# A change to a kernel

A Trainium2 kernel in raw Bass. Each change is traced through the code before it is run; then its result is given, and at the end why.

## The inputs

From the reference program:

~~~python
kernel_name = 'mk_gnn_resnorm_d2_gnn_r8_f34a00'
~~~

The reference program's inputs, by name, type and shape:

~~~text
x: float32 [3125, 1024]
src: int32 [50000]
dst: int32 [50000]
L0_gnn_W: float32 [1024, 1024]
L0_gnn_att_src: float32 [4, 256]
L0_gnn_att_dst: float32 [4, 256]
L0_gnn_bias: float32 [1024]
L1_gnn_rms_w: float32 [1024]
L1_gnn_W_down: float32 [1024, 256]
L1_gnn_Wl: float32 [256, 256]
L1_gnn_Wr: float32 [256, 256]
L1_gnn_att: float32 [4, 64]
L1_gnn_W_up: float32 [256, 1024]
~~~

## The kernel

This version passes the check below. Parts that the changes do not touch are left out, as marked.

~~~python
import concourse.bass as bass
from concourse import mybir
from contextlib import ExitStack
F32 = mybir.dt.float32
I32 = mybir.dt.int32
BF16 = mybir.dt.bfloat16
ALU = mybir.AluOpType
ACT = mybir.ActivationFunctionType
AX = mybir.AxisListType
P = 128
N, E, D, H, C = 3125, 50000, 1024, 4, 256
HID = 256
HD = HID // H
KD = D // P
KH = HID // P
NT = -(-N // P)
NP = NT * P
N_LAST = N - (NT - 1) * P
NC = -(-E // P)
NCF = E // P
E_LAST = E - NCF * P
NB = 4
U = 4
LOWT = BF16
WN = 64
NW = -(-N // WN)
NWP = 2 * NT
T = -(-(NC + NW - 1) // (2 * U)) * 2 * U
MISS = 4096.0
TB = T // NB
NG = T // U
NGC = -(-NC // U)
RINGC = 64
# ... lines 34 to 40 stand in the diff
BIG = 1e30
SLOPE = 0.2
LN_EPS = 1e-5
RMS_EPS = 1e-6
DEN_EPS = 1e-16
POOL_HEADS = 3
PARTS = 3
W9 = 2 * H + 1
XLW = HID + H
XRW = HID + 2 * H
ACC1 = HID + W9
def wait(eng, sem, value):
    if not isinstance(value, int) or value > 0:
        eng.wait_ge(sem, value)
class Chain:
    def __init__(self, eng, sem, per=0, base=0):
        self.eng, self.sem, self.per, self.base, self.k = eng, sem, per, base, 0
    def tile(self, t):
        assert self.k == (self.per if self.k else 0) or not self.per
        self.base, self.k = t * self.per, 0
    def __call__(self, ins):
        ins.then_inc(self.sem, 1)
        self.k += 1
        self.eng.wait_ge(self.sem, self.base + self.k)
def pipelined(eng, n, stages, ahead=4, ring=2, unroll=1):
    last = n + max(lag for lag, _ in stages)
# ... lines 67 to 76 left out
    if count:
        with eng.Fori(0, count) as i:
# ... lines 79 to 83 left out
def bc(ap, shape):
    return ap.to_broadcast(shape)
class StepTiles:
    def __init__(self, eng, dtab, name, steps=U, tiles=NT):
        self.eng, self.dtab, self.steps, self.tiles = eng, dtab, steps, tiles
        self.regs = [eng.alloc_register(f"{name}_d{j}") for j in range(steps)]
    def load(self, g):
        self.eng.reg_load(self.regs, self.dtab[0:1, bass.ds(g * self.steps, self.steps)])
        return [self.eng.snap(r, min_val=0, max_val=self.tiles - 1) for r in self.regs]
class PoolGather:
# ... lines 94 to 96 left out
    def wait(self, sem, value):
        if isinstance(value, int) and value <= 0:
            return
        self.pool.wait_ge(sem, value)
        self.pool.reg_alu(self.bound, self.bound, self.rows - 1, ALU.min)
    def rows_of(self, out, table, idx):
        return self.pool.indirect_dma_start(out, None, table, bass.IndirectOffsetOnAxis(ap=idx, axis=0),
                                            bounds_check=self.bound, oob_is_err=False)
ROW = E // 125
EC = -(-E // P)
# ... lines 107 to 109 left out
def order_edges(nc, sem, psum, dst, src, dst_t, src_t, bound, load_weights, arena,
                constants):
    assert KEY_BLOCKS * KEYS == E and ROW * 125 == E
    with ExitStack() as ph:
        def sb(name, shape, dt=F32):
            return ph.enter_context(nc.sbuf_tensor("order_" + name, shape, dt))
# ... lines 116 to 121 left out
        pair = sb("pair", [P, 2, EC], I32)
# ... lines 123 to 136 left out
        with nc.Block() as block:
            @block.gpsimd
            def _(pool):
                nc.gpsimd.memset(near[:], NO_DST).then_inc(s_pad, 1)
                nc.gpsimd.memset(one[:], 1.0).then_inc(s_pad, 1)
                nc.gpsimd.memset(pair[:], NO_DST).then_inc(s_pad, 1)
# ... lines 143 to 146 left out
                with pool.If_ne(unordered, 0):
# ... lines 148 to 155 left out
                    with pool.Fori(0, EC) as c:
                        nc.gpsimd.tensor_copy(place[:], rank_i[:, bass.ds(c, 1)]).then_inc(s_used, 1)
                        nc.gpsimd.tensor_copy(moved[:], pair[:, :, bass.ds(c, 1)].rearrange("p k a -> p (k a)"))\
                          .then_inc(s_used, 1)
                        scatter.wait(s_used, c * 2 + KEY_BLOCKS + 3)
                        for k, table in enumerate((dst_t, src_t)):
# ... lines 162 to 167 left out
            def _(sp):
# ... lines 169 to 179 left out
                with sp.If_ne(unordered, 0):
                    for k, v in enumerate((dst, src)):
                        sp.dma_start(pair[0:P - 1, k, :], v[0:(P - 1) * EC].rearrange("(p c) -> p c", c=EC))\
                          .then_inc(s_ld, 16)
                        sp.dma_start(pair[P - 1:P, k, 0:E_TAIL], v[(P - 1) * EC:E].rearrange("(a k) -> a k", a=1))\
                          .then_inc(s_ld, 16)
                    for b in range(KEY_BLOCKS):
                        wait(sp, s_used, b)
                        sp.dma_start(block_i[:], dst[b * KEYS:(b + 1) * KEYS].partition_broadcast(P))\
# ... lines 189 to 195 left out
            def _(dve):
# ... lines 197 to 206 left out
                with dve.If_ne(unordered, 0):
                    dve.wait_ge(s_ld, 16 * (N_CHECKED + 4))
                    dve.wait_ge(s_pad, 7)
                    link(nc.vector.tensor_copy(dst_key[:], pair[:, 0, :]))
                    link(nc.vector.tensor_scalar(dst_key[:], dst_key[:], float(KEYS), None, ALU.mult))
                    link(nc.vector.memset(rank[:], 0.0))
                    for b in range(KEY_BLOCKS):
# ... lines 214 to 223 left out
                        with dve.Fori(0, EC) as c:
# ... lines 225 to 235 left out
def gnn_kernel(nc, x, src, dst, w0, att_s, att_d, bias, rms_w, w_down, wl, wr, att1, w_up, out):
    dst_t = nc.dram_tensor("dst_ordered", (E,), I32, kind="Internal").ap()
    src_t = nc.dram_tensor("src_ordered", (E,), I32, kind="Internal").ap()
    edge_t = nc.dram_tensor("edge_table", (T, 4 * P), F32, kind="Internal").ap()
    local_t = nc.dram_tensor("local_dst", (T, P), BF16, kind="Internal").ap()
    low_t = nc.dram_tensor("src_low", (T, P), BF16, kind="Internal").ap()
# ... lines 242 to 247 left out
    def sem(name):
        return top.enter_context(nc.semaphore(name))
# ... lines 250 to 253 left out
    with top:
        def keep(name, shape, dt=F32):
            return top.enter_context(nc.sbuf_tensor(name, shape, dt))
        ident = keep("ident", [P, P])
        iotar = keep("iotar", [P, P])
        pidx = keep("pidx", [P, 1])
        ldst = keep("ldst", [P, T])
        wdst = keep("wdst", [P, T])
        isrc = keep("isrc", [P, T], I32)
        csrc = keep("csrc", [P, T], I32)
        isfirst = keep("isfirst", [P, T])
        tabs = keep("tabs", [P, T], I32)
# ... lines 266 to 270 left out
        any_f = keep("any_f", [H, T])
        any_b = keep("any_b", [H, T])
        w9 = keep("w9", [P, T, W9])
        nt0 = keep("nt0", [P, NT, PARTS, 2 * H], BF16)
        as0 = keep("as0", [P, NT, PARTS, H], BF16)
        chi = keep("chi", [P, NPICK, U])
# ... lines 277 to 281 left out
        ga = front.enter_context(nc.sbuf_tensor("ga", [P, NGC * U, H], F32))
        xT_all = acc[:].rearrange("p t (k n) -> p t k n", k=KD)
        bound = nc.gpsimd.alloc_register("row_bound")
        psum = top.enter_context(nc.psum_tensor("banks", [P, 8, 512], F32))
# ... lines 286 to 290 left out
        def fetch_sources(pool, turns):
            gather = PoolGather(pool, N, bound)
            for p in turns:
                if p >= 2:
                    gather.wait(s_ga[p % 2], 64 * (p // 2))
                    q = FETCHED[p - 2]
                    gather.wait(s_fetched, q)
                    nc.gpsimd.memset(tick[:, q:q + 1], 0).then_inc(s_fetched, 2 if q + 1 in PICKED else 1)
                if p < len(FETCHED):
                    for c in range(FETCHED[p] * U, (FETCHED[p] + 1) * U):
                        gather.rows_of(ga[:, c, :], as_t, csrc[:, c:c + 1]).then_inc(s_ga[p % 2], 16)
            return gather
        with ExitStack() as ph:
            def sb(name, shape, dt=F32):
                return ph.enter_context(nc.sbuf_tensor(name, shape, dt))
# ... lines 306 to 333 left out
            iotf = zacc[0:1].rearrange("p t n -> p (t n)")[:, 0:T]
# ... lines 335 to 386 left out
            s_low = setup_sem("s_low")
            s_lowst = setup_sem("s_lowst")
            def load_weights(sp):
                sp.dma_start(atts, att_s.rearrange("h c -> (h c)").partition_broadcast(P)).then_inc(s_att, 16)
                sp.dma_start(attd, att_d.rearrange("h c -> (h c)").partition_broadcast(P)).then_inc(s_att, 16)
# ... lines 392 to 402 left out
            def constants(pool):
# ... lines 404 to 419 left out
                nc.gpsimd.tensor_copy(iotar[:], ioti[:, 0:P]).then_inc(s_iota, 1)
                nc.gpsimd.iota(ioti[:, P:P + 1], pattern=[[0, 1]], base=0, channel_multiplier=1).then_inc(s_iota, 1)
                pool.wait_ge(s_iota, 7)
                nc.gpsimd.tensor_copy(pidx[:], ioti[:, P:P + 1]).then_inc(s_iota, 1)
                nc.gpsimd.memset(ones, 1.0).then_inc(s_iota, 1)
                nc.gpsimd.iota(ioty, pattern=[[1, T]], base=0, channel_multiplier=0).then_inc(s_iota, 1)
# ... lines 426 to 436 left out
            def in_turn(tile, pair, middle, late):
                for t in range(2 * LED):
                    tile(t)
                for p in range(NPAIR):
# ... lines 441 to 444 left out
                    pair(p)
# ... lines 446 to 448 left out
            with nc.Block() as block:
                @block.gpsimd
                def _(pool):
                    gather = PoolGather(pool, T, bound)
# ... lines 453 to 461 left out
                def _(sp):
# ... lines 463 to 488 left out
                    sp.wait_ge(s_low, 1)
                    sp.dma_start(low_t.rearrange("(b p) n -> p b n", b=NB), low16).then_inc(s_lowst, 16)
# ... lines 491 to 493 left out
                    with nc.allow_non_contiguous_dma(reason="four words a node"):
                        for i, tiles in enumerate((slice(0, HALF), slice(HALF, NT))):
# ... lines 496 to 502 left out
                def _(act):
# ... lines 504 to 522 left out
                    nc.scalar.activation(ldst[:], psum[:, 4, 0:T], ACT.Copy).then_inc(s_tq, 1)
                    nc.scalar.activation(wdst[:], psum[:, 7, 0:T], ACT.Copy).then_inc(s_tq, 1)
                    act.wait_ge(s_tp, 2)
                    nc.scalar.activation(any_f[:], psum[0:H, 4, 0:T], ACT.Copy)
                    nc.scalar.activation(any_b[:], psum[0:H, 5, 0:T], ACT.Copy)
                @block.tensor
                def _(pe):
# ... lines 530 to 553 left out
                    def sources():
                        pe.wait_ge(s_ci, 1)
                        pe.wait_ge(s_low, 1)
# ... lines 557 to 578 left out
                    for i, rows in enumerate((lrow, sv0, fv, wrow)):
# ... lines 580 to 584 left out
                    for i, v in enumerate((af, ab)):
# ... lines 586 to 592 left out
                def _(dve):
# ... lines 594 to 601 left out
                    for k in range(KD):
# ... lines 603 to 608 left out
                        for i, att in enumerate((atts, attd)):
# ... lines 610 to 617 left out
                    nc.vector.tensor_copy(mark0[:], pidx[:]).then_inc(s_wa, 1)
# ... lines 619 to 633 left out
                    link(nc.vector.tensor_copy(hi_i, low))
                    link(nc.vector.tensor_copy(hi, hi_i))
                    link(nc.vector.scalar_tensor_tensor(out=low, in0=hi, scalar=float(P), in1=ct[:, :, 0, :],
                                                        op0=ALU.mult, op1=ALU.is_gt))
                    link(nc.vector.tensor_tensor(hi, hi, low, ALU.subtract))
                    nc.vector.scalar_tensor_tensor(out=low16, in0=hi, scalar=-float(P), in1=ct[:, :, 0, :],
                                                   op0=ALU.mult, op1=ALU.add).then_inc(s_low, 1)
                    link(nc.vector.scalar_tensor_tensor(out=dneg[:], in0=ci[:], scalar=float(WN), in1=step128[:],
                                                        op0=ALU.mult, op1=ALU.subtract))
                    link(nc.vector.tensor_scalar(di[:], dneg[:], -1.0 / WN, None, ALU.mult))
                    link(nc.vector.tensor_scalar_min(dcl[:], di[:], float(NW - 1)))
                    link(nc.vector.tensor_scalar(over[:], dcl[:], 0.5, None, ALU.mult))
                    link(nc.vector.tensor_copy(halfi[:], over[:]))
                    link(nc.vector.tensor_copy(half[:], halfi[:]))
                    link(nc.vector.scalar_tensor_tensor(out=over[:], in0=half[:], scalar=2.0, in1=dcl[:],
                                                        op0=ALU.mult, op1=ALU.is_gt))
                    link(nc.vector.tensor_tensor(half[:], half[:], over[:], ALU.subtract))
                    link(nc.vector.scalar_tensor_tensor(out=toff[:], in0=half[:], scalar=-2.0, in1=dcl[:],
                                                        op0=ALU.mult, op1=ALU.add))
# ... lines 653 to 660 stand in the diff
                    for b in range(NB):
                        nc.vector.tensor_scalar(wrow[:, b, :], st[:, b, 1, :], dneg[:, b:b + 1], None, ALU.add)
                        nc.vector.tensor_scalar(lrow[:, b, :], st[:, b, 1, :], toff[:, b:b + 1], None, ALU.add)
                    link(nc.vector.tensor_copy(mark1[:], pidx[:]))
                    nc.vector.tensor_copy(lrow16, lrow).then_inc(s_l16, 1)
                    link(nc.vector.tensor_scalar(val, wrow, 0.0, None, ALU.is_ge))
                    link(nc.vector.scalar_tensor_tensor(out=val, in0=wrow, scalar=float(WN), in1=val,
                                                        op0=ALU.is_lt, op1=ALU.mult))
                    nc.vector.tensor_scalar(pen[:], val, BIG, -BIG, ALU.mult, ALU.add)
                    nc.vector.tensor_tensor(fv, st[:, :, 2, :], val, ALU.mult)
                    link(nc.vector.tensor_tensor(lv, st[:, :, 3, :], val, ALU.mult))
                    nc.vector.tensor_scalar(rs_f[:], fv, -BIG, None, ALU.mult)
                    link(nc.vector.tensor_scalar(val, val, -MISS, MISS, ALU.mult, ALU.add))
                    nc.vector.tensor_copy(sv0[:, :, 0:1], st[:, :, 0, 0:1])
                    link(nc.vector.tensor_tensor(sv0[:, :, 1:P], st[:, :, 0, 1:P], val[:, :, 1:P], ALU.add))
                    link(nc.vector.tensor_scalar(rs_b[:], lv, -BIG, None, ALU.mult))
                    for b in range(NB):
                        nc.vector.tensor_tensor_scan(lead_f[:, b, :], rs_f[:, b, :], rs_f[:, b, :], 0.0, ALU.min, ALU.min)
                        last = nc.vector.tensor_tensor_scan(val[:, b, ::-1], rs_b[:, b, ::-1], rs_b[:, b, ::-1], 0.0,
                                                            ALU.min, ALU.min)
                    link(last)
                    nc.vector.tensor_copy(af[:], bc(lead_f[:, :, P - 1:P], [TB, NB, H]))
                    nc.vector.tensor_copy(ab[:], bc(val[:, :, 0:1], [TB, NB, H])).then_inc(s_lw, 1)
# ... lines 684 to 699 left out
                    nc.vector.tensor_copy(isrc[:], psum[:, 5, 0:T]).then_inc(s_tq, 1)
                    nc.vector.tensor_copy(isfirst[:], psum[:, 6, 0:T]).then_inc(s_tq, 1)
                    dve.wait_ge(s_tp, 2)
                    nc.vector.tensor_copy(wtab, psum[0:1, 7, 0:T])
                    nc.vector.scalar_tensor_tensor(out=ctab, in0=psum[0:1, 7, 0:T], scalar=-1.0, in1=iotf,
                                                   op0=ALU.mult, op1=ALU.add)
                    nc.vector.tensor_copy(dtab, psum[0:1, 6, 0:T])
        scan = ScanSems(sem)
        s_clr = sem("rows_cleared")
        s_zero = sem("sums_cleared")
        s_r = [[sem(f"p2_r{i}_{j}") for j in range(U)] for i in range(3)]
        rows = w_sb[:].rearrange("p (g j) n -> p g j n", g=2)
        with ExitStack() as ph:
            def sb(name, shape, dt=F32):
                return ph.enter_context(nc.sbuf_tensor(name, shape, dt))
            xp_st = sb("xp_st", [P, 2, D])
            bias_bc = sb("bias_bc", [P, D])
            lt = sb("lt_bc", [P, GU, U, P], BF16)
            onehot_t = sb("onehot_t", [P, 2, U, P], BF16)
# ... lines 719 to 729 stand in the diff
                             for i in range(4))
            assert NB == 4 and KEPT + 8 < NU and GU * NU == NG
            s_bias = sem("p1_bias")
            s_xe = sem("p1_xe")
            s_xs = [sem(f"p1_xs{i}") for i in range(2)]
            s_lt = [sem(f"p1_lt{i}") for i in range(GU)]
            s_low = [sem(f"p1_low{i}") for i in range(2)]
            s_ot = sem("p1_ot")
            s_pg = sem("p1_pg")
            s_at = sem("p1_at")
            s_es = sem("p1_es")
            s_lg = sem("p1_lg")
            s_hl = sem("p1_onehot_low")
            s_hp = sem("p1_looked_up")
            s_hm = sem("p1_chosen")
            s_hd = sem("p1_picked")
            s_vd = sem("scan_v")
            s_ts = sem("scan_self")
            s_wv = sem("scan_wv")
            s_ws = sem("scan_ws")
            nc.clear_and_free_semaphores(setup_sems)
# ... lines 751 to 760 stand in the diff
                def _(pool):
                    fetch_sources(pool, range(EARLY, len(FETCHED) + 2))
                @block.sync
                def _(sp):
                    sp.dma_start(bias_bc[:], bias.partition_broadcast(P)).then_inc(s_bias, 16)
                    def store_xp(u, s, m):
                        sp.wait_ge(s_xe, u + 1)
                        sp.dma_start(xp_t[bass.ds(u * P, P), :], xp_st[:, s, :]).then_inc(s_xs[s], 16)
# ... lines 769 to 788 stand in the diff
                        nc.scalar.activation(sums, bc(pidx[:], [P, sums.shape[1]]), ACT.Copy, scale=0.0)
                    clear(zacc[:].rearrange("p t n -> p (t n)"))
                    act.wait_ge(s_xp, NU)
                    for t in [*range(KEPT), *range(KEPT + 8, NU)]:
                        clear(acc[:, t, :])
                    for b in range(NB):
                        act.wait_ge(s_ts, b + 1)
                        nc.scalar.activation(sv[:, b].rearrange("p h e -> p (h e)"), psum[0:TB, 4 + b, :], ACT.Copy)\
                            .then_inc(scan["sv"], 1)
                    def exponentials(b):
                        act.wait_ge(scan["m"], b + 1)
                        nc.scalar.activation(v[:, b], v[:, b], ACT.Exp)
                        nc.scalar.activation(sv[:, b], sv[:, b], ACT.Exp).then_inc(scan["e"], 1)
                    def take_weights(b):
                        act.wait_ge(scan["t4"], b + 1)
                        nc.scalar.activation(w9[:, b * TB:(b + 1) * TB, 0:H].rearrange("p t h -> p h t"),
                                             psum[:, 4 + 2 * (b % 2), 0:H * TB].rearrange("p (h t) -> p h t", h=H),
                                             ACT.Copy).then_inc(s_wv, 1)
                    exponentials(0)
                    exponentials(1)
                    exponentials(2)
                    take_weights(0)
                    exponentials(3)
                    for b in range(1, NB):
                        take_weights(b)
                    for i in range(4):
                        clear(acc[:, KEPT + i, :])
                @block.tensor
                def _(pe):
                    tiles = StepTiles(pe, dtab, "p1")
                    def look_up(g, i, s):
                        ds = tiles.load(g)
                        pe.wait_ge(s_ot, g + 1)
                        wait(pe, s_at, g - 1)
                        for j in range(U):
                            last = nc.tensor.matmul(
# ... lines 825 to 836 stand in the diff
                        if k0 == 0:
                            wait(pe, s_xe, u - 1)
                        for k in range(k0, k1):
                            for i in range(2):
                                last = nc.tensor.matmul(
                                    psum[:, 2 * r + i], xT_all[:, u, k, :],
                                    w_sb[:, k, i * 512:(i + 1) * 512], start=(k == 0), stop=(k == KD - 1))
                        if k1 == KD:
                            last.then_inc(s_xp, 1)
                    for k in range(FIRST_K, KD):
                        for i in range(2):
                            last = nc.tensor.matmul(psum[:, i], xT_all[:, 0, k, :], w_sb[:, k, i * 512:(i + 1) * 512],
                                                    start=False, stop=(k == KD - 1))
                    last.then_inc(s_xp, 1)
                    SLICES = ((0, 2), (2, 4), (4, 6), (6, 7), (7, 8))
# ... lines 852 to 859 stand in the diff
                    products(23, 1, 0, 2)
                    pe.wait_ge(s_lg, NG)
                    for b in range(NB):
                        for h in range(H):
                            last = nc.tensor.transpose(psum[0:TB, 4 + b, h * P:(h + 1) * P],
                                                       w9[:, b * TB:(b + 1) * TB, h], ident[:])
                        last.then_inc(scan["t1"], 1)
                    products(23, 1, 2, 3)
                    for b in range(NB):
                        pe.wait_ge(s_vd, b + 1)
                        for h in range(H):
                            last = nc.tensor.transpose(psum[0:TB, 4 + b, h * P:(h + 1) * P],
                                                       w9[:, b * TB:(b + 1) * TB, H + h], ident[:])
                        last.then_inc(s_ts, 1)
                    products(23, 1, 3, 6)
                    pe.wait_ge(scan["f1"], 1)
                    pe.wait_ge(scan["sv"], NB)
                    for b in range(NB):
# ... lines 878 to 882 left out
                    for b in range(NB):
                        nc.tensor.transpose(psum[0:TB, 6, b * H:(b + 1) * H], cf[:, b * TB:(b + 1) * TB], ident[0:H, 0:H])
                        last = nc.tensor.transpose(psum[0:TB, 6, (NB + b) * H:(NB + b + 1) * H],
                                                   cb[:, b * TB + 1:(b + 1) * TB + 1], ident[0:H, 0:H])
# ... lines 887 to 907 left out
                def _(dve):
                    nc.vector.tensor_copy(w9[:, :, 2 * H], isfirst[:])
                    chunks = StepTiles(dve, ctab, "p1_c", U, NGC * U)
                    last_group = dve.alloc_register("p1_last")
                    group_of = dve.alloc_register("p1_last_bounded")
                    def onehots(g, i, s, m):
                        dve.wait_ge(s_lt[i], 16 * m + 16)
                        wait(dve, s_pg, g - 1)
                        nc.vector.tensor_scalar(onehot_t[:, s].rearrange("p j e -> p (j e)"),
                                                lt[:, i].rearrange("p j e -> p (j e)"), pidx[:], None,
                                                ALU.is_equal).then_inc(s_ot, 1)
                    def reduce(g, i, s):
                        dve.wait_ge(s_pg, g + 1)
                        pv = psum[:, 4 + s, 0:U * PARTS * 2 * H].rearrange("p (j k n) -> p j n k", k=PARTS, n=2 * H)
                        nc.vector.tensor_reduce(out=at_dst[:, i], in_=pv, op=ALU.add, axis=AX.X).then_inc(s_at, 1)
                    def logits(g, i, s, picks):
                        cs = chunks.load(g)
                        dve.reg_alu(last_group, chunks.regs[U - 1], 2, ALU.logical_shift_right)
                        dve.reg_alu(group_of, last_group, 0, ALU.max)
                        dve.wait_ge(s_at, g + 1)
                        wait(dve, s_hd, picks)
                        dve.wait_ge(s_fetched, dve.snap(group_of, min_val=0, max_val=NGC - 1) + 1)
                        for j in range(U):
                            last = nc.vector.tensor_tensor(esum[:, s, j], at_dst[:, i, j, 0:H],
                                                           ga[:, bass.ds(cs[j], 1), :].rearrange("p a n -> p (a n)"), ALU.add)
                        last.then_inc(s_es, 1)
                        nc.vector.tensor_copy(w9[:, bass.ds(g * U, U), H:2 * H], at_dst[:, i, :, H:2 * H])
# ... lines 935 to 958 stand in the diff
                            dve.wait_ge(s_bias, 16)
                        dve.wait_ge(s_xp, u + 1)
                        wait(dve, s_xs[r], 16 * m)
                        nc.vector.tensor_tensor(xp_st[:, r], psum[:, 2 * r:2 * r + 2].rearrange("p a b -> p (a b)"),
                                                bias_bc[:], ALU.add).then_inc(s_xe, 1)
                    def turn(u, r, i, static, first=False, last=False):
                        g = GU * u + i
                        if not last:
                            onehots(g, i, (GU * r + i) % 2, u)
                        if not (first and g < 1) and not (last and i > 0):
# ... lines 969 to 975 stand in the diff
                    def unit(u, r, static):
# ... lines 977 to 1004 stand in the diff
                                                bc(pen[:, b, :].unsqueeze(1), [TB, H, P]), ALU.add).then_inc(s_vd, 1)
                    for b in range(NB):
                        dve.wait_ge(s_vd, b + 1)
                        for h in range(H):
                            nc.vector.tensor_tensor_scan(fw[:, b, h, :], rs_f[:, b, :], v[:, b, h, :], -BIG, ALU.add, ALU.max)
                            last = nc.vector.tensor_tensor_scan(bw[:, b, h, ::-1], rs_b[:, b, ::-1], v[:, b, h, ::-1], -BIG,
                                                                ALU.add, ALU.max)
                    last.then_inc(scan["f1"], 1)
                    dve.wait_ge(scan["t2"], 1)
                    nc.vector.tensor_tensor_scan(cf[:, 1:T + 1], any_f[:], psum[0:H, 4, 0:T], -BIG, ALU.add, ALU.max)
                    nc.vector.tensor_tensor_scan(cb[:, T - 1::-1], any_b[:, ::-1], psum[0:H, 5, T - 1::-1], -BIG,
                                                 ALU.add, ALU.max).then_inc(scan["c"], 1)
                    dve.wait_ge(scan["f1"], 1)
                    dve.wait_ge(scan["sv"], NB)
                    for b in range(NB):
                        last = nc.vector.tensor_tensor(fw[:, b], fw[:, b], bw[:, b], ALU.max)
                    link(last)
                    for b in range(NB):
# ... lines 1023 to 1034 left out
                    def shift(b, done):
                        dve.wait_ge(scan["chain"], done)
                        nc.vector.tensor_tensor(v[:, b], v[:, b], fw[:, b], ALU.subtract)
                        nc.vector.tensor_tensor(sv[:, b], sv[:, b], fw[:, b], ALU.subtract).then_inc(scan["m"], 1)
                    def first_weights(b):
                        dve.wait_ge(scan["t4"], b + 1)
                        nc.vector.tensor_tensor(w9[:, b * TB:(b + 1) * TB, H:2 * H].rearrange("p t h -> p h t"),
                                                psum[:, 5 + 2 * (b % 2), 0:H * TB].rearrange("p (h t) -> p h t", h=H),
                                                bc(isfirst[:, b * TB:(b + 1) * TB].unsqueeze(1), [P, H, TB]), ALU.mult)\
# ... lines 1044 to 1062 left out
        with ExitStack() as ph:
            def sb(name, shape, dt=F32):
                return ph.enter_context(nc.sbuf_tensor(name, shape, dt))
# ... lines 1066 to 1074 left out
            with nc.Block() as block:
                @block.gpsimd
                def _(pool):
                    nc.gpsimd.memset(acc[:, NU:NT, :], 0.0).then_inc(s_zero, 1)
# ... lines 1079 to 1081 left out
                    for i in range(T):
# ... lines 1083 to 1119 left out
                def _(dve):
                    tiles = StepTiles(dve, wtab, "p2", U, NW)
                    def group(g, s, m, build=True, add=True):
                        if add:
                            ds = tiles.load(g - 1)
                        if isinstance(g, int) and g == 1:
                            dve.wait_ge(s_zero, 1)
                        for j in range(U):
# ... lines 1128 to 1135 left out
                            if build and j == 0:
                                wait(dve, s_mm, (g - 1) * U)
                                wait(dve, s_pa, (g - 1) * U)
                                nc.vector.tensor_tensor(
                                    onehot[:, s], bc(iotar[:, 0:WN].unsqueeze(1), [P, U, WN]),
                                    bc(wdst[:, bass.ds(g * U, U)].unsqueeze(2), [P, U, WN]), ALU.is_equal).then_inc(s_o, 1)
                                if isinstance(g, int) and g == 0:
# ... lines 1143 to 1145 left out
                    pipelined(dve, NG, [(0, lambda g, s, m: group(g, s, m, True, not (isinstance(g, int) and g == 0)))], unroll=2)
# ... lines 1147 to 1152 left out
        with ExitStack() as ph:
            def sb(name, shape, dt=F32):
                return ph.enter_context(nc.sbuf_tensor(name, shape, dt))
# ... lines 1156 to 1195 left out
            with nc.Block() as block:
# ... lines 1197 to 1212 left out
                def _(sp):
# ... lines 1214 to 1221 left out
                    def load(t, s, m):
                        s2, m2, s3, m3 = slots(s, m)
                        wait(sp, S["mv"], t - 2)
                        if isinstance(t, int) and t == 0:
                            sp.wait_ge(S["clr"], 1)
                        rows = N_LAST if isinstance(t, int) and t == NT - 1 else P
                        sp.dma_start(xpt[:, s3, :], xp_t[bass.ds(t * P, P), :]).then_inc(s_ld[s3], 16)
                        sp.dma_start(xin[0:rows, s3, :], x[bass.ds(t * P, rows), :]).then_inc(s_ld[s3], 16)
                    def load_weights(t, s, m):
                        if not isinstance(t, int) or t:
# ... lines 1232 to 1235 left out
                        sp.dma_start(att_bc[:], att1.rearrange("h c -> (h c)").partition_broadcast(P)).then_inc(S["ldw"], 16)
# ... lines 1237 to 1292 left out
                def _(pe):
# ... lines 1294 to 1322 left out
                    def left_right(t, s, m):
                        s2, m2, s3, m3 = slots(s, m)
                        pe.wait_ge(S["hT"], t + 1)
                        if isinstance(t, int) and t == 0:
# ... lines 1327 to 1336 left out
                def _(dve):
# ... lines 1338 to 1343 left out
                    def prepare(t, s, m):
                        if not isinstance(t, int) or t:
# ... lines 1346 to 1418 left out
        with ExitStack() as ph:
            def sb(name, shape, dt=F32):
                return ph.enter_context(nc.sbuf_tensor(name, shape, dt))
# ... lines 1422 to 1443 left out
            with nc.Block() as block:
                @block.gpsimd
                def _(pool):
                    gather = PoolGather(pool, N, bound)
                    for g in range(NGC + 2):
# ... lines 1449 to 1452 left out
                        if g < NGC:
# ... lines 1454 to 1460 left out
                def _(sp):
                    chunks = StepTiles(sp, ctab, "q1_s", U, NGC * U)
# ... lines 1463 to 1465 left out
                    def store_rows(g, s, m):
# ... lines 1467 to 1472 left out
                        sp.wait_ge(s_fetched, sp.snap(group_of, min_val=0, max_val=NGC - 1) + 1)
# ... lines 1474 to 1481 left out
                def _(act):
                    act.dma_start(att_bc[:], att1.rearrange("h c -> (h c)").partition_broadcast(P)).then_inc(s_att, 16)
                    def load(g, s, m):
                        wait(act, s_ot, g - (LTR - 1))
                        act.dma_start(lt[:, s].rearrange("p j e -> p (j e)"),
                                      local_t[bass.ds(g * U, U), :].rearrange("j e -> (j e)").partition_broadcast(P))\
                           .then_inc(s_lt[s], 16)
                    def next_load(g, s, m):
                        if not isinstance(g, int) or g >= LTR:
# ... lines 1491 to 1505 left out
                def _(pe):
                    tiles = StepTiles(pe, dtab, "q1")
                    chunks = StepTiles(pe, ctab, "q1_c", U, NGC * U)
# ... lines 1509 to 1511 left out
                    def group(g, s2, m):
# ... lines 1513 to 1519 left out
                        done = pe.snap(group_of, min_val=0, max_val=NGC - 1) + 1
                        pe.wait_ge(s_ot, g + 1)
                        if isinstance(g, int):
                            for p, (t0, t1) in enumerate(PIECES):
# ... lines 1524 to 1531 left out
                        pe.wait_ge(s_fetched, done)
# ... lines 1533 to 1540 left out
                def _(dve):
                    def onehots(g, s, m):
                        dve.wait_ge(s_lt[s], 16 * m + 16)
                        wait(dve, s_pg, g - 1)
                        nc.vector.tensor_scalar(onehot_t[:, s % 2].rearrange("p j e -> p (j e)"),
                                                lt[:, s].rearrange("p j e -> p (j e)"), pidx[:], None,
                                                ALU.is_equal).then_inc(s_ot, 1)
                    def next_onehots(g, s, m):
                        if not isinstance(g, int) or g >= 2:
                            onehots(g, s, m)
                    def reduce(g, s, m):
                        s = s % 2
                        dve.wait_ge(s_sc, g + 1)
                        nc.vector.scalar_tensor_tensor(out=prod[:, s], in0=psum[:, 4 * s:4 * s + 4, 0:HID], scalar=0.0,
                                                       in1=bc(att_relu[:].unsqueeze(1), [P, U, HID]),
# ... lines 1556 to 1579 left out
        with ExitStack() as ph:
            def sb(name, shape, dt=F32):
                return ph.enter_context(nc.sbuf_tensor(name, shape, dt))
            U2 = 2 * U
            NG2 = T // U2
# ... lines 1585 to 1596 left out
            with nc.Block() as block:
                @block.sync
                def _(sp):
                    def load(g, s, m):
                        if isinstance(g, int) and g < FIRST:
# ... lines 1602 to 1605 left out
                    def load_last(g, s, m):
                        if not isinstance(g, int) or g != 2:
# ... lines 1608 to 1614 left out
                def _(pool):
                    waits = PoolGather(pool, N, bound)
                    def weigh(g, s, m):
                        waits.wait(s_mm, (g - 1) * U2)
                        waits.wait(s_r[s], 16 * m + 16)
                        nc.gpsimd.tensor_tensor(
                            msg[:, s, :, 0:POOL_HEADS * HD].rearrange("p j (h c) -> p j h c", c=HD),
                            rows[:, s, :, 0:POOL_HEADS * HD].rearrange("p j (h c) -> p j h c", c=HD),
                            bc(w9[:, bass.ds(g * U2, U2), 0:POOL_HEADS].unsqueeze(3), [P, U2, POOL_HEADS, HD]),
# ... lines 1624 to 1651 left out
                def _(dve):
                    tiles = StepTiles(dve, dtab, "r1", U2)
                    def build(g, s, m):
                        wait(dve, s_mm, (g - 1) * U2)
                        nc.vector.tensor_tensor(
                            onehot[:, s], bc(iotar[:].unsqueeze(1), [P, U2, P]),
                            bc(ldst[:, bass.ds(g * U2, U2)].unsqueeze(2), [P, U2, P]), ALU.is_equal).then_inc(s_o, 1)
# ... lines 1659 to 1668 left out
                    dve.wait_ge(s_acc, T)
                    nc.vector.tensor_tensor(acc1[:, :, HID:ACC1], acc1[:, :, HID:ACC1], acc1_odd[:, :, HID:ACC1], ALU.add)
        with ExitStack() as ph:
            def sb(name, shape, dt=F32):
                return ph.enter_context(nc.sbuf_tensor(name, shape, dt))
# ... lines 1674 to 1692 left out
            with nc.Block() as block:
                @block.sync
                def _(sp):
                    def load_x1(t, s, m):
                        if isinstance(t, int) and t < 2:
# ... lines 1698 to 1700 left out
                    def store(t, s, m):
                        sp.wait_ge(F["o"], t + 1)
                        rows = N_LAST if isinstance(t, int) and t == NT - 1 else P
# ... lines 1704 to 1708 left out
                def _(pool):
                    nc.gpsimd.memset(eps[:], LN_EPS).then_inc(F["eps"], 1)
                    pool.wait_ge(F["z"], 1)
                    for i, (t0, t1) in enumerate(SELF_PIECES):
                        pool.wait_ge(s_last[1], 16)
                        v = xl_in[:, t0:t1, :].rearrange("p t (h c) -> p t h c", h=H)
                        nc.gpsimd.tensor_tensor(v, v, bc(sw[:, t0:t1, :].unsqueeze(3), [P, t1 - t0, H, HD]), ALU.mult)\
# ... lines 1716 to 1761 left out
                def _(dve):
# ... lines 1763 to 1771 left out
                    def add_self(t, s, m):
                        dve.wait_ge(F["g0"], t + 1)
                        if isinstance(t, int):
                            for i, (t0, t1) in enumerate(SELF_PIECES):
# ... lines 1776 to 1802 left out
def divisor(nc, link, z9, noself, wself, rz, sw, eps):
    link(nc.vector.tensor_scalar(noself[:], z9[:, :, 2 * H], -1.0, 1.0, ALU.mult, ALU.add))
    link(nc.vector.tensor_tensor(wself[:], z9[:, :, H:2 * H], bc(noself[:].unsqueeze(2), [P, NT, H]), ALU.add))
# ... lines 1806 to 1820 left out
def weigh_edges(nc, scan, tag, psum, w9, ident, isfirst, rs_f, rs_b, lead, pen, any_f, any_b, sums,
                first_rows):
    with ExitStack() as ph:
        def sb(name, shape, dt=F32):
            return ph.enter_context(nc.sbuf_tensor(f"{tag}_{name}", shape, dt))
# ... lines 1826 to 1829 left out
        cf = sb("cf", [H, T + 1])
        cb = sb("cb", [H, T + 1])
        cin = sb("cin", [TB, 2, NB, H])
        with nc.Block() as block:
# ... lines 1834 to 1844 left out
            def _(pe):
# ... lines 1846 to 1858 left out
                for b in range(NB):
                    nc.tensor.transpose(psum[0:TB, 2, b * H:(b + 1) * H], cf[:, b * TB:(b + 1) * TB], ident[0:H, 0:H])
                    last = nc.tensor.transpose(psum[0:TB, 2, (NB + b) * H:(NB + b + 1) * H],
                                               cb[:, b * TB + 1:(b + 1) * TB + 1], ident[0:H, 0:H])
# ... lines 1863 to 1884 left out
            def _(dve):
                link = Chain(dve, scan["chain"], base=scan.base["chain"])
                nc.vector.memset(cf[:], -BIG)
                nc.vector.memset(cb[:], -BIG)
                for b in range(NB):
                    dve.wait_ge(scan["t1"], scan.base["t1"] + b + 1)
                    link(nc.vector.tensor_tensor(v[:, b], psum[0:TB, b, :].rearrange("p (h e) -> p h e", h=H),
                                                 bc(pen[:, b, :].unsqueeze(1), [TB, H, P]), ALU.add))
                for b in range(NB):
                    for h in range(H):
                        nc.vector.tensor_tensor_scan(fw[:, b, h, :], rs_f[:, b, :], v[:, b, h, :], -BIG, ALU.add, ALU.max)
                        last = nc.vector.tensor_tensor_scan(bw[:, b, h, ::-1], rs_b[:, b, ::-1], v[:, b, h, ::-1], -BIG,
# ... lines 1897 to 1899 left out
                nc.vector.tensor_tensor_scan(cf[:, 1:T + 1], any_f[:], psum[0:H, 0, 0:T], -BIG, ALU.add, ALU.max)
                nc.vector.tensor_tensor_scan(cb[:, T - 1::-1], any_b[:, ::-1], psum[0:H, 1, T - 1::-1], -BIG,
# ... lines 1902 to 1919 left out
                def shift(b, done):
                    dve.wait_ge(scan["chain"], done)
# ... lines 1922 to 1932 left out
                for b in range(NB):
                    dve.wait_ge(scan["t4"], scan.base["t4"] + b + 1)
                    nc.vector.tensor_tensor(w9[:, b * TB:(b + 1) * TB, H:2 * H].rearrange("p t h -> p h t"),
                                            psum[:, 4 + b, 0:H * TB].rearrange("p (h t) -> p h t", h=H),
                                            bc(isfirst[:, b * TB:(b + 1) * TB].unsqueeze(1), [P, H, TB]), ALU.mult)
# ... lines 1938 to 1956 left out
~~~

## The check

Each version is built for the chip and then run in the instruction-level simulator with its race detector on. The run must end, and the outputs must be finite and agree with the reference within bounds. A version can fail by a data race, a semaphore race, a deadlock, NaN or inf, wrong values, a read of memory that it has not written, or a refusal by the build. The simulator fills memory that was never written with NaN and refuses most reads of bytes that still belong to an earlier tile.

## Change 1, to the kernel above

~~~diff
--- before.py
+++ after.py
@@ -34,7 +34,9 @@
 GU = 5
 NU = NG // GU
 LAG = 3
-PICKED = [q for q in range(NGC) if q % GU == GU - 1]
+PICKS = (2, 4)
+PICK_UNITS = NGC // GU
+PICKED = [q for q in range(PICK_UNITS * GU) if q % GU in PICKS]
 FETCHED = [q for q in range(NGC) if q % GU != GU - 1]
 NPICK = len(PICKED)
 NO_DST = 8191
@@ -653,8 +655,9 @@
                     link(nc.vector.scalar_tensor_tensor(out=toff[:], in0=toff[:], scalar=float(WN), in1=dneg[:],
                                                         op0=ALU.mult, op1=ALU.add))
                     dve.wait_ge(s_cs, 1)
-                    nc.vector.tensor_copy(chi[:], psum[:, 5, (GU - 1) * U:(GU - 1) * U + NPICK * GU * U]
-                                          .rearrange("p (q j) -> p q j", j=GU * U)[:, :, 0:U])
+                    for n, i in enumerate(PICKS):
+                        nc.vector.tensor_copy(chi[:, n::2, :], psum[:, 5, 0:PICK_UNITS * GU * U]
+                                              .rearrange("p (q j) -> p q j", j=GU * U)[:, :, i * U:(i + 1) * U])
                     nc.vector.tensor_copy(csrc[:], psum[:, 7, 0:T]).then_inc(s_csrc, 1)
                     dve.wait_ge(s_lowst, 16)
                     dve.wait_ge(s_st, 16 * NB)
@@ -719,11 +722,10 @@
             at_dst = sb("at_dst", [P, GU, U, 2 * H])
             esum = sb("esum", [P, 2, U, H])
             low_bc = sb("low_bc", [P, 2, U, P], BF16)
-            onehot_low = sb("onehot_low", [P, U, P], BF16)
-            onehot_hi = sb("onehot_hi", [P, U, NT])
+            onehot_low = sb("onehot_low", [P, 2, U, P], BF16)
+            onehot_hi = sb("onehot_hi", [P, 2, U, NT])
             picked = sb("picked", [P, U, NT, H])
-            cf = sb("l0_cf", [H, T + 1])
-            cb = sb("l0_cb", [H, T + 1])
+            cf, cb = (a[:].rearrange("p i j e -> p (i j e)").bitcast(F32)[0:H, 0:T + 1] for a in (low_bc, onehot_low))
             cin = sb("l0_cin", [TB, 2, NB, H])
             KEPT = 12
             v, sv, fw, bw = (acc[0:TB, KEPT + 2 * i:KEPT + 2 * i + 2, :].rearrange("p t (b h e) -> p (t b) h e", b=2, h=H)
@@ -751,10 +753,10 @@
             def pairs(eng, unit):
                 for u in range(2):
                     unit(u, u, u)
-                with eng.Fori(1, (NPICK - 1) // 2) as pair:
+                with eng.Fori(1, PICK_UNITS // 2) as pair:
                     for r in range(2):
                         unit(2 * pair + r, r, 0)
-                for u in range(NPICK - 1, NU):
+                for u in range(2 * (PICK_UNITS // 2), NU):
                     unit(u, u % 2, u)
             with nc.Block() as block:
                 @block.gpsimd
@@ -769,20 +771,20 @@
                     pipelined(sp, NT, [(0, store_xp)], 2, 2)
                 @block.scalar
                 def _(act):
-                    def load_low(u, r):
-                        wait(act, s_hl, u - 1)
-                        act.dma_start(low_bc[:, r].rearrange("p j e -> p (j e)"),
-                                      low_t[bass.ds((GU * u + GU - 1) * U, U), :].rearrange("j e -> (j e)")
-                                      .partition_broadcast(P)).then_inc(s_low[r], 16)
+                    def load_low(u, n):
+                        wait(act, s_hl, 2 * u + n - 1)
+                        act.dma_start(low_bc[:, n].rearrange("p j e -> p (j e)"),
+                                      low_t[bass.ds((GU * u + PICKS[n]) * U, U), :].rearrange("j e -> (j e)")
+                                      .partition_broadcast(P)).then_inc(s_low[n], 16)
                     def load_lt(g, i):
                         wait(act, s_ot, g - (GU - 1))
                         act.dma_start(lt[:, i].rearrange("p j e -> p (j e)"),
                                       local_t[bass.ds(g * U, U), :].rearrange("j e -> (j e)").partition_broadcast(P))\
                            .then_inc(s_lt[i], 16)
                     def unit(u, r, static):
-                        if static < NPICK:
-                            load_low(u, r)
                         for i in range(GU):
+                            if i % 2 == 0 and i // 2 < 2 and static < PICK_UNITS:
+                                load_low(u, i // 2)
                             load_lt(GU * u + i, i)
                     pairs(act, unit)
                     def clear(sums):
@@ -825,12 +827,12 @@
                                 psum[:, 4 + s, j * PARTS * 2 * H:(j + 1) * PARTS * 2 * H], onehot_t[:, s, j, :],
                                 nt0[:, bass.ds(ds[j], 1)].rearrange("p a k n -> p (a k n)"), start=True, stop=True)
                         last.then_inc(s_pg, 1)
-                    def look_up_sources(u):
-                        pe.wait_ge(s_hl, u + 1)
-                        wait(pe, s_hm, u)
+                    def look_up_sources(u, n):
+                        pe.wait_ge(s_hl, 2 * u + n + 1)
+                        wait(pe, s_hm, 2 * u + n)
                         for j in range(U):
                             for k in range(PARTS):
-                                last = nc.tensor.matmul(psum[:, 6, j * NT * H:(j + 1) * NT * H], onehot_low[:, j, :],
+                                last = nc.tensor.matmul(psum[:, 6, j * NT * H:(j + 1) * NT * H], onehot_low[:, n, j, :],
                                                         as0[:, :, k, :], start=(k == 0), stop=(k == PARTS - 1))
                         last.then_inc(s_hp, 1)
                     def products(u, r, k0, k1):
@@ -852,8 +854,8 @@
                     def unit(u, r, static):
                         for i, (k0, k1) in enumerate(SLICES):
                             look_up(GU * u + i, i, (GU * r + i) % 2)
-                            if i == 1 and static < NPICK:
-                                look_up_sources(u)
+                            if i in (1, 3) and static < PICK_UNITS:
+                                look_up_sources(u, i // 2)
                             products(u + 1, 1 - r, k0, k1)
                     for u in range(NU):
                         unit(u, u % 2, u)
@@ -935,24 +937,24 @@
                         dve.wait_ge(s_es, g + 1)
                         nc.vector.scalar_tensor_tensor(out=w9[:, bass.ds(g * U, U), 0:H], in0=esum[:, s], scalar=SLOPE,
                                                        in1=esum[:, s], op0=ALU.mult, op1=ALU.max).then_inc(s_lg, 1)
-                    def compare_sources(u, r, m):
-                        dve.wait_ge(s_low[r], 16 * m + 16)
-                        wait(dve, s_hp, u)
-                        nc.vector.tensor_scalar(onehot_low[:].rearrange("p j e -> p (j e)"),
-                                                low_bc[:, r].rearrange("p j e -> p (j e)"), pidx[:], None,
+                    def compare_sources(u, n):
+                        dve.wait_ge(s_low[n], 16 * u + 16)
+                        wait(dve, s_hp, 2 * u + n - 1)
+                        nc.vector.tensor_scalar(onehot_low[:, n].rearrange("p j e -> p (j e)"),
+                                                low_bc[:, n].rearrange("p j e -> p (j e)"), pidx[:], None,
                                                 ALU.is_equal).then_inc(s_hl, 1)
                         nc.vector.tensor_tensor(
-                            onehot_hi[:], bc(iotar[:, 0:NT].unsqueeze(1), [P, U, NT]),
-                            bc(chi[:, bass.ds(u, 1), :].rearrange("p a j -> p (a j)").unsqueeze(2), [P, U, NT]),
+                            onehot_hi[:, n], bc(iotar[:, 0:NT].unsqueeze(1), [P, U, NT]),
+                            bc(chi[:, bass.ds(2 * u + n, 1), :].rearrange("p a j -> p (a j)").unsqueeze(2), [P, U, NT]),
                             ALU.is_equal)
-                    def pick_sources(u):
-                        dve.wait_ge(s_hp, u + 1)
+                    def pick_sources(u, n):
+                        dve.wait_ge(s_hp, 2 * u + n + 1)
                         nc.vector.tensor_tensor(
                             picked[:], psum[:, 6, 0:U * NT * H].rearrange("p (j t h) -> p j t h", j=U, t=NT),
-                            bc(onehot_hi[:].unsqueeze(3), [P, U, NT, H]), ALU.mult).then_inc(s_hm, 1)
-                        dve.wait_ge(s_hm, u + 1)
+                            bc(onehot_hi[:, n].unsqueeze(3), [P, U, NT, H]), ALU.mult).then_inc(s_hm, 1)
+                        dve.wait_ge(s_hm, 2 * u + n + 1)
                         nc.vector.tensor_reduce(
-                            out=ga[:, bass.ds((GU * u + GU - 1) * U, U), :],
+                            out=ga[:, bass.ds((GU * u + PICKS[n]) * U, U), :],
                             in_=picked[:].rearrange("p j t h -> p j h t"), op=ALU.add, axis=AX.X).then_inc(s_hd, 1)
                     def evict_xp(u, r, m):
                         if isinstance(u, int) and u == 0:
@@ -969,7 +971,7 @@
                             reduce(g - 1, (i - 1) % GU, (GU * r + i - 1) % 2)
                         if not (first and g < 1 + LAG):
                             k = i - 1 - LAG
-                            done = u + (1 if k == GU - 1 else 0) if k >= 0 else u - 1 + (1 if k == -1 else 0)
+                            done = 2 * (u if k >= 0 else u - 1) + sum(k % GU >= i for i in PICKS)
                             if static:
                                 done = min(done, NPICK)
                             logits(g - 1 - LAG, k % GU, (GU * r + k) % 2, done)
@@ -977,28 +979,30 @@
                         m = u // 2 if isinstance(u, int) else None
                         for i in range(GU):
                             turn(u, r, i, isinstance(u, int), isinstance(u, int) and u == 0)
-                            if i == 0 and static < NPICK:
-                                compare_sources(u, r, LOOP[0] if m is None else m)
+                            if i in (0, 2) and static < PICK_UNITS:
+                                compare_sources(u, i // 2)
+                            if i == 0 and static <= PICK_UNITS and not (isinstance(u, int) and u == 0):
+                                pick_sources(u - 1, 1)
                             if i == 1:
                                 evict_xp(u, r, LOOP[0] if m is None else m)
-                            if i == 3 and static < NPICK:
-                                pick_sources(u)
+                            if i == 3 and static < PICK_UNITS:
+                                pick_sources(u, 0)
                     LOOP = [None]
                     for u in range(2):
                         unit(u, u, u)
-                    with dve.Fori(1, (NPICK - 1) // 2) as pair:
+                    with dve.Fori(1, PICK_UNITS // 2) as pair:
                         LOOP[0] = pair
                         for r in range(2):
                             unit(2 * pair + r, r, 0)
-                    for u in range(NPICK - 1, NU):
+                    for u in range(2 * (PICK_UNITS // 2), NU):
                         unit(u, u % 2, u)
                     for i in range(LAG + 1):
                         turn(NU, NU % 2, i, True, last=True)
                         if i == 1:
                             evict_xp(NU, NU % 2, NU // 2)
                     link = Chain(dve, scan["chain"])
-                    nc.vector.memset(cf[:], -BIG)
-                    nc.vector.memset(cb[:], -BIG)
+                    nc.vector.memset(cf, -BIG)
+                    nc.vector.memset(cb, -BIG)
                     for b in range(NB):
                         dve.wait_ge(scan["t1"], b + 1)
                         nc.vector.tensor_tensor(v[:, b], psum[0:TB, 4 + b, :].rearrange("p (h e) -> p h e", h=H),
~~~

### Trace

Step 1. The hunks in order.
- H1: `PICKS = (2, 4)`, `PICK_UNITS`, and a new `PICKED`. `FETCHED` is a context line and stays. This feeds `NPICK`, `chi`, `tick` and `s_fetched`.
- H2: `chi` is filled by two strided copies from PSUM bank 5.
- H3: `onehot_low` and `onehot_hi` get two slots. `cf` and `cb` become F32 views of `low_bc` and `onehot_low`.
- H4: bounds of `pairs`.
- H5: ACT `load_low(u, n)` with `s_hl` and `s_low[n]`.
- H6, H7: PE `look_up_sources(u, n)` at i = 1 and 3, with `s_hl`, `s_hm`, `s_hp`, bank 6.
- H8: DVE `compare_sources` and `pick_sources` by (u, n), writing `ga`.
- H9, H10: the `done` count for `s_hd`, placement of the picks, loop bounds, and memsets of `cf` and `cb`.

Step 2. Constants. NC = 391, NW = 49, T = 440, NG = 110, NGC = 98, NU = 22, TB = 110, NT = 25. `PICK_UNITS` = 98 // 5 = 19. `PICKED` = 2, 4, 7, 9, ..., 92, 94, so NPICK = 38. The assert `KEPT + 8 < NU` is 20 < 22.

Step 3. H2. The source `psum[:, 5, 0:380]` splits into 19 blocks of 20 columns; i*U is 8 and 16. `chi[:, n::2, :]` has 19 rows, so entry 2u+n holds group 5u+PICKS[n]. The read `chi[:, bass.ds(2 * u + n, 1), :]` matches. VectorE may read PSUM, and one tensor input is used. This closes.

Step 4. H3, aliasing. 2*4*128 bf16 is 1024 elements, or 512 fp32 words, and 441 are used. Does anyone still read these bytes at `nc.vector.memset(cf, -BIG)`? `low_bc` is last read by DVE in compare number 37, and its DMA was waited for by `s_low[1]`. `onehot_low` is last read by PE look-up 37; `pick_sources(18, 1)` in unit 19 waits `s_hp` >= 38 on DVE, before the memsets. PE reads the views only after the scan has been signalled. The aliasing is covered. The added space is about 1 KiB and 400 bytes, against two removed buffers of 1764 bytes each.

Step 5. H4 and H10 bounds. Units 0 and 1 are peeled. Fori(1, 9) covers u = 2..17. The tail is 18..21. All 22 units run once, and `static < 19` admits u = 18 only in the tail. The `pick_sources(u - 1, 1)` condition gives units 1..19, thus n=1 picks of 0..18. Complete.

Step 6. H5. With k = 2u+n, `wait(act, s_hl, 2 * u + n - 1)` means compare k-2 has finished, which is the previous reader of slot n. DVE waits `16 * u + 16` on `s_low[n]`, one DMA in flight per semaphore since the next one waits for the compare. Nothing is wrong there.

Step 7. H6 to H8, slots. Compare k waits `s_hp` >= k-1, so look-up k-2, the last reader of `onehot_low` slot n, is done. Look-up k waits `s_hl` >= k+1 and `s_hm` >= k, so bank 6 was read by multiply k-1. `onehot_hi` slot 0 for u+1 is written after pick (u,0) at i = 3 of the previous unit; slot 1 at i = 2 of u+1 follows pick (u,1) at i = 0. Look-up k reaches `s_hp` after `onehot_hi`'s user needs it, and both writer and reader of `onehot_hi` are DVE instructions, with a DVE wait on `s_pg` between them for a look-up that itself waited for an `s_ot` increment issued after the write.

Step 8. Deadlock by hand, unit u. DVE i=0: compare (u,0). PE i=1: look-up 2u, needing `s_hm` >= 2u, given by pick (u-1,1) at DVE i=0. DVE i=2: compare (u,1). DVE i=3: turn 3 waits `s_pg` up to 5u+3, which PE gives at i=2; then pick (u,0). PE i=3: look-up 2u+1 needs `s_hm` >= 2u+1, met. DVE i=0 of u+1 waits `s_pg` >= 5u+5, from PE i=4, which is past look-up 2u+1. No cycle appears.

Step 9. H9. i=4 gives k=0 and done = 2u. i=1 gives k%5 = 2 and done = 2(u-1)+1, covering pick (u-1,0). i=3 gives k%5 = 4 and done = 2u, covering pick (u-1,1), issued at i=0. The last turns are clipped to 38. The count is right for the picks.

Step 10. H1 against `fetch_sources`. Question: are the fetched groups still disjoint from the picked groups? `FETCHED = [q for q in range(NGC) if q % GU != GU - 1]` contains 0, 1, 2, 3, 5, 6, 7, 8, ... Groups 2, 7, 12, ..., 92 lie in both lists. For group 7, Pool issues `gather.rows_of(ga[:, c, :], as_t, csrc[:, c:c + 1])` for c = 28..31, and DVE `pick_sources(1, 0)` writes `ga[:, bass.ds((5 + 2) * 4, 4), :]`, the same columns. Two writers of the same SBUF bytes now exist.

Step 11. Does a wait order them? `pick_sources` waits only `s_hp` and `s_hm`, from PE and DVE. At pick (1,0), g is 8 and the newest `logits` handled group 4. Its `s_fetched` wait asks for at most 5, which says nothing of group 7. In the other direction Pool waits only `s_ga` and `s_fetched`, both of its own making, never `s_hd`. The value of `EARLY` is in left-out lines, yet 19 groups overlap, and the `range(EARLY, len(FETCHED) + 2)` turns run beside DVE for the later ones. Nothing printed orders these writes.

Step 12. The `s_fetched` count also drifts. The increment is `2 if q + 1 in PICKED else 1`. q=0 gives 1, q=1 gives 3 (2 is picked), q=2 gives 4, q=3 gives 6. The count is 6 where groups 0..4 should give 5. Per unit of five it rises by 6, so by group 50 it is ten ahead. `dve.wait_ge(s_fetched, ... + 1)` then passes before the gather of the group read has landed: with 60 reached after q=48, a `logits` whose last chunk is in group 55 asks 56 and can pass before that group's gather has landed. The Trainium skill's DMA page says only the completion semaphore shows that data has landed. That is a second unordered pair, DMA write against DVE read of `ga`.

Step 13. Could this show as something else first? Both writers aim at nearly equal values, so wrong values are not the early sign. Pool's own `gather.wait(s_fetched, q)` only passes sooner, so no hang follows. The `s_fetched` increments all come from Pool, in order, so the doubled step is not itself a semaphore race.

Step 14. Weighing. The slots, banks, aliases and pick counts of the new two-pick scheme close. The unchanged `FETCHED` does not: the gather and the DVE reduce write the same `ga` columns with no edge between them, on every schedule, and the early `s_fetched` adds a read race later. The forecast is that the race detector reports `ga`.

Verdict before the run: it fails with a data race (chance of passing: 4 in 100).

### Result

The version failed with a data race.

~~~text
RaceCondition: Single-core race (core 0)
WRITE(ga) without proper synchronization with prior op WRITE(ga) that updates p1_ga0 to 80, but this WRITE only waited on p1_ga0 >= 64. The prior op is SDMA packets on SWDGE queue 0 (qPoolDynamic) engines 0,1,2,3,4,5,6,7,8,9,10,11,12,13,14,15 (#12 on engine 0).
Prior Instruction I-1703 :  PL DMACopy out=[dt.float32@ga_set+32:[[1568, 128], [1, 4]]] in=[dt.float32@a_src_table_set:[[4, 3200], [1, 4]], dt.int32@csrc_set+8:[[440, 128], [1, 1]], R[Pool_row_bound]] queue=qPoolDynamic mode=Copy oob_is_err=False cce_op=AluOpType.bypass single_packet=False ant_dge_precooked=False  update:S[p1_ga0]+=16
Current Instruction I-8062 : DVE TensorReduce wait:S[p1_chosen]>=1 out=[dt.float32@ga_set+32:[[1568, 128], [1, 16]]] in=[dt.float32@picked_set:[[400, 128], [100, 4], [1, 4], [4, 25]]] op=AluOpType.add axis=AxisListType.X  update:S[p1_picked]++1
~~~

## Trying a fix

Step 10 found it. Offset 32 in `ga` is column 8, the start of group 2. I-1703 is Pool's gather of it, taking `p1_ga0` to 80; I-8062 is the reduce of `pick_sources(0, 0)`. `FETCHED` must omit every picked group, which also cures step 12's count.

~~~diff
--- before.py
+++ after.py
@@ -38,5 +38,5 @@
 PICK_UNITS = NGC // GU
 PICKED = [q for q in range(PICK_UNITS * GU) if q % GU in PICKS]
-FETCHED = [q for q in range(NGC) if q % GU != GU - 1]
+FETCHED = [q for q in range(NGC) if q not in PICKED]
 NPICK = len(PICKED)
 NO_DST = 8191
~~~

The lists now split the 98 groups into 38 picked and 60 fetched, so each column of `ga` has one writer. `s_fetched` becomes 1, 3, 5, 6, 8, 10 after groups 0, 1, 3, 5, 6, 8, and ends at 98, as each `gather.wait(s_fetched, q)` expects. The risk left is a left-out use of `EARLY` or of the shorter list, or a fault in the `cf` and `cb` views that the race hid. Chance of passing: 87 in 100.

The patched version passed the check.

The run confirms that, in the simulator, complementary lists remove the race and that the two-pick scheme around them holds; the patched version was not run on a chip. The patch cures the fault: it adds no wait and gives up no part of the change. The lists and the `s_fetched` count were mended by one line, so no run tested the count alone. The printed code shows no other place to mend.

## Why change 1 failed

The deciding rule is that two writes to the same bytes, from a DMA and from an engine, must be ordered; with no drain or barrier between them, as here, that takes a wait. It comes from the message, and the Trainium skill's DMA page agrees: data has landed only once the full completion count has arrived.

Before the change no such wait was needed. `PICKED` and `FETCHED` were complements, so each column of `ga` had one writer.

A chip has the same unordered writes. The two values should nearly agree, so that pair alone may do little. The inflated `s_fetched` lets `logits` read a column whose gather has not landed, which could give wrong values on a chip (not run).

The trace in hindsight. Step 10 decided it. Its example is one unit later than the group that the message shows.

Step 7 is false where it says "Look-up k reaches `s_hp` after `onehot_hi`'s user needs it". `pick_sources` waits `s_hp` >= 2u+n+1, so look-up k comes before the multiply. Its slot conclusion still holds.

Step 12's second fault recounts correctly, but the failing run stopped before showing it. The patched version does not have it.

Step 11 noted that `EARLY` is left out and did not rest on it. The passing run, in the simulator, supports steps 4 to 9 on aliases, slots and waits, apart from that sentence of step 7.

To carry over. When a change widens one of two lists that must divide the same groups between two writers, recompute the other list and check that the two are disjoint and complete. Recount any semaphore whose increment depends on membership in one of them.
